# Long convolution, attention, gated MLP and routed experts over eight sequences

A Trainium2 kernel in raw Bass, and a series of changes to it. Each change is traced through the code, then its result is given.

The kernel takes eight sequences of 256 tokens through a long convolution done by Fourier matrices (names A), causal attention with a gated MLP (C and B), a second token mixer with routing and a shared expert (D and S), and then a loop over chunks of routed experts. `turns` makes PE, ACT, DVE and Pool walk one list of part names, `TURN`. A and C parts work on the newest batch, B parts one batch behind and D parts two behind, and `LAST` finishes the final batch. During the turns the PSUM tensor `bank` is mostly divided by use: banks 0 to 3 for attention and MLP, 4 and 5 for A and C, 6 and 7 for D. SP loads `uT` and, in `stack_up`, passes the bf16 parts of queries and keys through DRAM into `stack`. Counted semaphores, waited on through `need` and `wait_ge`, order the work.

## The inputs

The reference program's inputs, by name, type and shape:

~~~text
L0_attn_u: float32 [8, 256, 256]
L0_attn_Wq: float32 [256, 256]
L0_attn_bq: float32 [256]
L0_attn_Wk: float32 [256, 256]
L0_attn_bk: float32 [256]
L0_attn_Wv: float32 [256, 256]
L0_attn_bv: float32 [256]
L0_attn_convq_w: float32 [256, 1, 3]
L0_attn_convq_b: float32 [256]
L0_attn_convk_w: float32 [256, 1, 3]
L0_attn_convk_b: float32 [256]
L0_attn_ssm_kernel: float32 [256, 256]
L0_attn_D_skip: float32 [256]
L0_attn_Wo: float32 [256, 256]
L0_attn_bo: float32 [256]
L0_ffn_ln1_w: float32 [256]
L0_ffn_ln2_w: float32 [256]
L0_ffn_Wq: float32 [256, 256]
L0_ffn_Wk: float32 [256, 256]
L0_ffn_Wv: float32 [256, 256]
L0_ffn_Wo: float32 [256, 256]
L0_ffn_A: float32 [256, 16]
L0_ffn_B: float32 [16, 1024]
L0_ffn_W_in_base: float32 [1024, 256]
L0_ffn_W_up_base: float32 [1024, 256]
L0_ffn_W_down: float32 [256, 1024]
L1_attn_Wq: float32 [256, 256]
L1_attn_Wk: float32 [256, 256]
L1_attn_Wv: float32 [256, 256]
L1_attn_Wo: float32 [256, 256]
L1_ffn_gate_w: float32 [64, 256]
L1_ffn_experts_w1: float32 [64, 176, 256]
L1_ffn_experts_w2: float32 [64, 256, 176]
L1_ffn_shared_gate_up: float32 [704, 256]
L1_ffn_shared_down: float32 [256, 352]
~~~

## The kernel

This version passes the check below. Parts that the changes do not touch are left out, as marked.

~~~python
from contextlib import ExitStack
import numpy as np
import concourse.bass as bass
from concourse import mybir
P = 128
NB, L, D = 8, 256, 256
KT = D // P
TT = L // P
NT = NB * TT
HEADS, HD = 16, 16
PAIR = 2 * HD
GROUPS = P // PAIR
F_MLP = 1024
FT = F_MLP // P
R_MOD = 16
MOD_SCALE = 0.1
E_N, I_N, TOPK = 64, 176, 6
IH = I_N // 2
SH_I = 2 * I_N
SH_TILES = [(0, 128), (128, 128), (256, SH_I - 256)]
PAIRS = NB * L * TOPK
CHUNKS = E_N + (PAIRS - E_N) // P
CAP = P + NB * L
SPARE = CHUNKS - PAIRS // P
X_ROWS = E_N * CAP + (SPARE + 1) * P
XW = D + 8
Y_ROWS = PAIRS + (E_N + SPARE + 1) * P
NFFT = 2 * L
FREQ_TILES = L // P
RING = 6
YG = 4
HEAD = 9
LN_EPS, RMS_EPS = 1e-5, 1e-6
NEG = -1e38
RSQRT_MAGIC = 0x5F3759DF
ROUND = 8388608.0
F32, BF16 = mybir.dt.float32, mybir.dt.bfloat16
I32, U32 = mybir.dt.int32, mybir.dt.uint32
ALU = mybir.AluOpType
ACT = mybir.ActivationFunctionType
AX = mybir.AxisListType.X
VEC = {"bq": 0, "bk": 2, "bv": 4, "cqb": 6, "ckb": 8, "skip": 10, "ln1": 12, "ln2": 14, "cqw": 16, "ckw": 22}
VEC_N = 28
CST = {"ident": 0, "iota": 128, "region": 192, "even": 256, "odd": 257, "chunk": 258, "token": 260}
CST_N = 260 + TT
CSB = {"ident": 0, "ones": 128, "before": 256, "open": 384, "causal": 512}
CSB_N = 640
def constants():
    p = np.arange(P)
    c = np.zeros((P, CST_N), np.float32)
    c[:, 0:128] = np.eye(P)
    c[:, 128:192] = np.arange(E_N)
    c[:, 192:256] = np.arange(E_N) * CAP + P
    c[:, 256] = np.where(p % PAIR < HD, HD ** -0.5, 0)
    c[:, 257] = np.where(p % PAIR < HD, 0, HD ** -0.5)
    c[:, 258] = 2 * p
    c[:, 259] = 2 * p + 1
    c[:, 260:] = (np.arange(TT) * P + p[:, None]) * TOPK
    blank = np.full((E_N + SPARE + 1, P, XW - D), -1, np.float32)
    blank[:, :, 0] = PAIRS + np.arange((E_N + SPARE + 1) * P).reshape(-1, P)
    b = np.zeros((P, CSB_N), np.float32)
    b[:, 0:128] = np.eye(P)
    b[:, 128:256] = 1
    b[:, 256:384] = p[:, None] < p[None, :]
    tri = np.where(p[None, :] <= p[:, None], 0, NEG)
    b[:, 512:640] = tri
    t = np.arange(L)[:, None]
    f = np.arange(L)[None, :]
    w = 2 * np.pi * ((t * f) % NFFT) / NFFT
    re, im = np.cos(w), -np.sin(w)
    sign = 1.0 - 2.0 * (np.arange(L) % 2)
    im_packed = im.copy()
    im_packed[:, 0] = sign
    re_nyq = re[:, :P].copy()
    re_nyq[:, 0] = sign
    fwd = np.concatenate([re, im_packed, im[:, :P], re_nyq], 1)
    fwd = fwd.reshape(KT, P, 6 * P).transpose(1, 0, 2)
    weight = np.where(np.arange(L) == 0, 1.0, 2.0)[:, None] / NFFT
    ire = weight * re.T
    iim = weight * im.T
    iim[0] = sign / NFFT
    inv = np.concatenate([ire, iim], 0).reshape(2 * FREQ_TILES, P, L).transpose(1, 0, 2)
    return {
        "blank": blank, "cst": c, "csb": b.astype(mybir.dt.np(BF16)),
        "fwd": np.ascontiguousarray(fwd, np.float32), "inv": np.ascontiguousarray(inv, np.float32),
    }
def build(nc, d):
    x_rows = nc.dram_tensor("x_rows", (X_ROWS, XW), F32, kind="Internal").ap()
    q_parts = nc.dram_tensor("q_parts", (3, P, KT * L), BF16, kind="Internal").ap()
    k_parts = nc.dram_tensor("k_parts", (5, P, KT * L), BF16, kind="Internal").ap()
    y_rows = nc.dram_tensor("y_rows", (Y_ROWS, D), F32, kind="Internal").ap()
    with ExitStack() as ctx:
        def sb(name, shape, dt=F32):
            return ctx.enter_context(nc.sbuf_tensor(name, shape, dt))
        def sem(name):
            return ctx.enter_context(nc.semaphore(name))
        bank = ctx.enter_context(nc.psum_tensor("bank", [P, 8, 512], F32))
        cst, csb = sb("cst", [P, CST_N]), sb("csb", [P, CSB_N], BF16)
        ident, iota, region = cst[:, 0:128], cst[:, 128:192], cst[:, 192:256]
        even, odd, chunk_no, token_row = cst[:, 256:257], cst[:, 257:258], cst[:, 258:260], cst[:, 260:]
        identb, onesb, beforeb = csb[:, 0:128], csb[:, 128:256], csb[:, 256:384]
        masks = [csb[:, 640 - w:640].rearrange("p (o k) -> p o k", o=1).broadcast_to([P, 4 * P // w, w]) for w in (P, L)]
        vec = sb("vec", [P, VEC_N])
        fwd, inv = sb("fwd", [P, KT, 6 * P]), sb("inv", [P, 2 * FREQ_TILES, L])
        ssm = sb("ssm", [P, KT, D])
        a_w = {n: sb(f"a_w{n}", [P, KT, D]) for n in "qkvo"}
        bo = sb("bo", [P, D])
        b_w = {n: sb(f"b_w{n}", [P, KT, D]) for n in "qkv"}
        b_wo = sb("b_wo", [P, KT, D])
        b_a, b_b = sb("b_a", [P, KT, R_MOD]), sb("b_b", [R_MOD, F_MLP])
        w_in, w_up = sb("w_in", [P, KT, F_MLP]), sb("w_up", [P, KT, F_MLP])
        w_down = sb("w_down", [P, FT, D])
        d_w = {n: sb(f"d_w{n}", [P, KT, D]) for n in "qkvo"}
        gate_w = sb("gate_w", [P, KT, E_N])
        sh_gu = sb("sh_gu", [P, KT, 2 * SH_I])
        sh_dn = sb("sh_dn", [P, len(SH_TILES), D])
        X = sb("X", [P, NT, D])
        TOPW = sb("TOPW", [P, NT, TOPK])
        uT = sb("uT", [P, KT, L])
        q_sb, k_sb = sb("q_sb", [P, KT, L + 2]), sb("k_sb", [P, KT, L + 2])
# ... lines 121 to 143 left out
        UNITS = GROUPS + 2 * GROUPS
# ... lines 145 to 177 left out
        def ring(n, *shape):
            return [again(*shape) for _ in range(n)]
# ... lines 180 to 194 left out
        S = {n: sem(n) for n in (
# ... lines 196 to 203 left out
            "f_ld0 f_ld1 f_ld2 f_ld3 f_st0 f_st1   f_diag f_sum f_r f_out n_varF n_invF").split()}
        def need(eng, name, value):
            if isinstance(value, int) and value <= 0:
                return
            eng.wait_ge(S[name], value)
        def first(b):
            return isinstance(b, int) and b == 0
        def alone(eng):
            if eng.engine == nc.vector.engine:
                eng.memset(spare[:, 0:1], 0.0)
            else:
                eng.tensor_tensor(spare[:, 1:2], ones_row[:, 0:1], ones_row[:, 1:2], ALU.mult).then_inc(S["p_spare"], 1)
        class Chain:
            def __init__(self, eng, name, per):
                self.eng, self.name, self.per, self.k, self.b = eng, name, per, 0, 0
            def start(self, b):
                self.b, self.k = b, 0
            def step(self, ins):
                self.k += 1
                ins.then_inc(S[self.name], 1)
            def wait(self):
                self.eng.wait_ge(S[self.name], self.b * self.per + self.k)
            def link(self, ins):
                self.step(ins)
                self.wait()
        TURN = """A1 A1b D1 u0 A1q A1k D2k A2 u1 D2x D2v u2 A3a D2q u3 D2w A3b A3p u4 D3 t0 u5 D3n A4a u6 D3o D4 A4b u7 A4z
            S0 u8 A5 D4l u9 A5n S1 D4m u10 A5o S2 u11 A6n u12 D4t u13 A6o t1 SD B6a B6c B6b D4k f0 C1 f1 D5 f2 C2 D5p f3 D4w f4 C2v D5h
            f5 f6 f7 C2h B8 D6""".split()
        LAST = "D1 D2k D2x D2v D2q D2w D3 D3n D3o D4 D4l D4m D4t D4k D5 D5p D5h D6 S0 S1 S2 D4w SD".split()
        LAG = {"A": 0, "C": 0, "B": 1, "D": 2}
        STAGE = {"u": "B", "t": "B", "f": "B", "S": "D"}
        def turns(eng, parts):
            def turn(it, order=TURN):
                for name in order:
                    b = it - LAG[STAGE.get(name[0], name[0])]
                    if isinstance(b, int) and not 0 <= b < NB:
                        continue
                    if name in parts:
                        parts[name](b)
            for it in range(3):
                turn(it)
            with eng.Fori(3, NB) as it:
                turn(it)
            turn(NB)
            turn(NB + 1, LAST)
        class Chunk:
            def __init__(self, i, off):
                self.i, self.off, self.no = i, off, i * RING + off
            def slot(self, n):
                return self.off % n
            def before(self, n):
                return self.i * (RING // n) + self.off // n
        def chunk_values(eng, c):
# ... lines 257 to 262 left out
            def step(i, off):
                for lag, work in enumerate(skewed):
                    c = Chunk(i, off - lag)
                    if work and (not isinstance(c.no, int) or 0 <= c.no < CHUNKS):
                        work(c)
# ... lines 268 to 278 left out
        def pair_loop(eng, skewed):
            def step(i, off):
                for lag, work in enumerate(skewed):
                    pair = i * 2 + (off - lag)
                    if work and (not isinstance(pair, int) or 0 <= pair < NT // 2):
                        work(pair, (off - lag) % 2, i + (off - lag) // 2 + 1)
# ... lines 285 to 290 left out
            for off in range(len(skewed) - 1):
                step(NT // 4, off)
        def unit_heads(u):
            if u < GROUPS:
                return [(u, eh, par) for eh in range(KT) for par in range(2)]
            return [((u - GROUPS) // KT, (u - GROUPS) % KT, par) for par in range(2)]
        block = ctx.enter_context(nc.Block())
        def psum(n, a=0, b=512):
            return bank[:, n, a:b]
        def psum3(n):
            return bank[:, n, :].rearrange("p (a b) -> p a b", a=2)
        @block.sync
        def _(sp):
# ... lines 304 to 309 left out
            sp.dma_start(a_w["o"][:], d["a_wo"]).then_inc(S["ld_ssm"], 16)
            for t, n in ((b_wo, "b_wo"), (b_a, "b_a"), *((b_w[n], f"b_w{n}") for n in "qkv")):
                sp.dma_start(t[:], d[n]).then_inc(S["ld_b"], 16)
            for t, n in ((b_b, "b_b"), (w_in, "w_in"), (w_up, "w_up"), (w_down, "w_down")):
                sp.dma_start(t[:], d[n]).then_inc(S["ld_mlp"], 16)
            for n in "qkvo":
                sp.dma_start(d_w[n][:], d[f"d_w{n}"]).then_inc(S["ld_d"], 16)
            sp.dma_start(gate_w[:], d["gate_w"]).then_inc(S["ld_d"], 16)
            sp.dma_start(sh_gu[:], d["sh_gu"]).then_inc(S["ld_d"], 16)
            sp.dma_start(sh_dn[:, 0:2, :], d["sh_dn"][0:256].rearrange("(k p) n -> p k n", p=P)).then_inc(S["ld_d"], 16)
            sp.dma_start(sh_dn[0:SH_I - 256, 2, :], d["sh_dn"][256:SH_I]).then_inc(S["ld_d"], 16)
            def next_uT(b):
                sp.wait_ge(S["a_v"], b)
                n = slice(b, b + 1) if isinstance(b, int) else bass.ds(b, 1)
                sp.dma_start(uT[:], d["uT"][n].rearrange("o p k l -> p (o k) l")).then_inc(S["ld_uT"], 16)
            def stack_up(b):
                def rows(t, a, z):
                    return t[a:z].rearrange("n (e h) c -> (n e) (h c)", e=HD)
                need(sp, "b_third", b * 2 + 1)
                need(sp, "st_q", b * 48)
                sp.dma_start(q_parts.rearrange("n p c -> p n c"), part["q"].rearrange("p n k l -> p n (k l)")).then_inc(S["st_qw"], 16)
                need(sp, "b_third", b * 2 + 2)
                need(sp, "st_k", b * 48)
                for a, n in ((0, 3), (3, 2)):
                    sp.dma_start(k_parts[a:a + n].rearrange("n p c -> p n c"), part["k"][:, 0:n].rearrange("p n k l -> p n (k l)")
                                 ).then_inc(S["st_kw"], 16)
                need(sp, "b_s", b * UNITS)
                for n, t, done, first_rows in (("q", q_parts, 16, (0, 0, 0)), ("k", k_parts, 32, (1, 2, 0))):
                    need(sp, f"st_{n}w", (b + 1) * done)
                    for j, a in enumerate(first_rows):
                        parts = 3 if j < 2 else 2
                        sp.dma_start(stack[n][j * 3 * HD:(j * 3 + parts) * HD].rearrange("p h k l -> p (h k l)"),
                                     rows(t, a, a + parts)).then_inc(S[f"st_{n}"], 16)
            next_uT(1)
            sp.wait_ge(S["set_pool"], 1)
            def blank(rows, at, n):
                sp.dma_start(rows[:, :, 0:D], zeros[:].rearrange("p (o d) -> p o d", o=1).broadcast_to([P, n, D])
                             ).then_inc(S["r_fill"], 16)
                sp.dma_start(rows[:, :, D:XW], d["blank"][at:at + n].rearrange("n p w -> p n w")).then_inc(S["r_fill"], 16)
            blank(x_rows[0:E_N * CAP].rearrange("(e c) d -> c e d", c=CAP)[0:P], 0, E_N)
            blank(x_rows[E_N * CAP:].rearrange("(n p) d -> p n d", p=P), E_N, SPARE + 1)
            stack_up(0)
            with sp.Fori(2, NB) as b:
                next_uT(b)
                stack_up(b - 1)
            stack_up(NB - 1)
            sp.wait_ge(S["r_table"], 1)
            def load(c):
                s = c.slot(RING)
                e, row = chunk_values(sp, c)
                if first(c.no):
                    sp.wait_ge(S["d_scat"], 16 * TT * TOPK * NB)
                need(sp, "m_xT", c.no - (RING - 1))
                need(sp, "m_ids", c.no - (RING - 1))
                sp.dma_start(xc_row[s], x_rows[bass.ds(row, P), :]).then_inc(S[f"m_x{s}"], 16)
                need(sp, "m_h", c.no - (RING - 1))
                sp.dma_start(w1[s], d["e_w1"][bass.ds(e, 1)].rearrange("o p k i -> p (o k) i")).then_inc(S[f"m_w{s}"], 16)
            chunk_loop(sp, [load])
        @block.gpsimd
        def _(pool):
            for t in (q_sb, k_sb):
                pool.memset(t[:, :, 0:2], 0.0)
            pool.memset(v1[:, :, :, HD:HD + 1], 1.0)
# ... lines 373 to 384 left out
            def inverse_root(which):
                m = nrm[which]
                def part(b):
                    need(pool, m["var"], b + 1)
                    pool.tensor_tensor(m["y"][:], m["v"][:], minus_half[:], ALU.pow).then_inc(S[m["inv"]], 1)
                return part
            def C2v(b):
                for i, n in enumerate("qk"):
                    need(pool, "b_second", b * 2 + i + 1)
                    pool.tensor_tensor(part[n][:, 2], rest[n][:], part[n][:, 1], ALU.subtract).then_inc(S["b_third"], 1)
            def C2h(b):
                need(pool, "b_xT", b + 1)
                need(pool, "b_gu", b * FT)
                at = VEC["ln2"]
                pool.tensor_tensor(h2T[:], xnT[:], vec[:, at:at + KT].rearrange("p (k o) -> p k o", o=1).broadcast_to([P, KT, L]),
                                   ALU.mult).then_inc(S["b_h2"], 1)
            def D6(b):
                need(pool, "p_spare", b)
                if first(b):
# ... lines 404 to 406 left out
                for tt in range(TT):
                    for k in range(TOPK):
                        n = tt * TOPK + k
                        pool.indirect_dma_start(x_rows, bass.IndirectOffsetOnAxis(ap=desti[:, n:n + 1].bitcast(U32), axis=0),
                                                x3_row[:, tt, :], None).then_inc(S["d_scat"], 16)
            turns(pool, {"A3p": A3, "C2v": C2v, "C2h": C2h, "D6": D6, "D3n": inverse_root("D"), "A5n": inverse_root("A"), "A6n": inverse_root("R"),
                         "B8": inverse_root("B")})
# ... lines 414 to 427 left out
        def _(pe):
# ... lines 429 to 440 left out
            def turn(out, x):
                return pe.transpose(out, x, ident)
            def turn_tiles(out, x):
# ... lines 444 to 446 left out
                return t
            def A1(b):
                need(pe, "ld_uT", b * 16 + 16)
                if first(b):
                    pe.wait_ge(S["ld_a"], 48)
                need(pe, "b_v_out", b)
                project(psum(4), a_w["q"], uT).then_inc(S["a_q"], 1)
            def A1b(b):
                need(pe, "b_rest", b * 2)
                project(psum(5), a_w["k"], uT).then_inc(S["a_k"], 1)
                need(pe, "a_q_out", b + 1)
                project(psum(4), a_w["v"], uT).then_inc(S["a_v"], 1)
            def A2(b):
                if first(b):
                    pe.wait_ge(S["ld_cst"], 32)
# ... lines 462 to 471 left out
            def forward(part):
                def A3(b):
                    if part == 0:
                        need(pe, "a_kvT_out", b + 1)
                        need(pe, "a_v_out", b + 1)
                    for n in range(part * FREQ_TILES, (part + 1) * FREQ_TILES):
                        for kt in range(KT):
                            mm = pe.matmul(psum(4 + part, (n % 2) * D, (n % 2 + 1) * D), fwd[:, kt, n * P:(n + 1) * P],
                                           kvT[:, kt, :], start=(kt == 0), stop=(kt == KT - 1))
                    mm.then_inc(S["a_X"], 1)
                return A3
            def inverse(dh):
                def A4(b):
                    if dh == 0:
                        need(pe, "a_Y", b + 1)
                    for n in range(2 * FREQ_TILES):
                        y = Yre if n < FREQ_TILES else Yim
                        mm = pe.matmul(psum(4, dh * L, (dh + 1) * L), y[:, n % FREQ_TILES, dh * P:(dh + 1) * P],
                                       inv[:, n, :], start=(n == 0), stop=(n == 2 * FREQ_TILES - 1))
                    mm.then_inc(S["a_y"], 1)
                return A4
            def A5(b):
                need(pe, "a_zq", b + 1)
                by_token(psum(5), z, a_w["o"]).then_inc(S["a_o"], 1)
            def C1(b):
                if first(b):
                    pe.wait_ge(S["ld_b"], 80)
# ... lines 499 to 506 left out
                turn_tiles(psum(5), xn).then_inc(S["b_hT"], 1)
            def C2(b):
                need(pe, "b_h1", b + 1)
                need(pe, "a_z", b + 1)
                project(psum(4), b_w["q"], h1T).then_inc(S["b_q"], 1)
                need(pe, "b_xT", b + 1)
                project(psum(5), b_w["k"], h1T).then_inc(S["b_k"], 1)
            def C2v(b):
                need(pe, "b_rest", b * 2 + 1)
                by_token(psum(4), h1T, b_w["v"]).then_inc(S["b_v"], 1)
            def scores(b, u):
                if u == 0:
                    need(pe, "b_act", b * FT)
                    need(pe, "st_q", (b + 1) * 48)
                    need(pe, "st_k", (b + 1) * 48)
                if u == 1:
                    need(pe, "b_r", b)
                if u >= 2:
                    need(pe, "b_exp", b * UNITS + u - 1)
                n = u % 2
                w = P if u < GROUPS else L
                pe.matmul(bank[:, n, :].rearrange("p (h k) -> p h k", k=w), identb, masks[u >= GROUPS], start=True, stop=False,
                          skip_group_check=True)
                for h, (g, eh, par) in enumerate(unit_heads(u)):
                    mm = pe.matmul(psum(n, h * w, (h + 1) * w), stack["q"][:, 2 * g + par, eh, w - P:w],
                                   stack["k"][:, 2 * g + par, eh, 0:w], start=False, stop=True, skip_group_check=True)
                mm.then_inc(S["b_s"], 1)
            def turn_probs(b, u):
                need(pe, "b_exp", b * UNITS + u + 1)
                if u:
                    need(pe, "b_pT_out", b * UNITS + u)
                for j in range(4):
                    t = turn(psum(2, j * P, (j + 1) * P), prob[:, u % 2, j * P:(j + 1) * P])
                t.then_inc(S["b_pT"], 1)
            def values(b, u):
                need(pe, "b_pT_out", b * UNITS + u + 1)
                if u == 0:
                    need(pe, "b_v_out", b + 1)
                if u == GROUPS:
                    need(pe, "b_att", b * 2 + 1)
                for h, (g, eh, par) in enumerate(unit_heads(u)):
                    head = eh * 8 + 2 * g + par
                    out = psum(3, head * (HD + 1), (head + 1) * (HD + 1))
                    if u < GROUPS:
# ... lines 551 to 556 left out
            def unit(u):
                def part(b):
                    if u < UNITS:
                        scores(b, u)
                    if 1 <= u <= UNITS:
                        turn_probs(b, u - 1)
                    if 2 <= u:
                        values(b, u - 2)
                return part
            def B6a(b):
                need(pe, "b_att", b * 2 + 2)
                turn_tiles(psum(0), att).then_inc(S["b_attT"], 1)
            def B6c(b):
                need(pe, "b_exp", (b + 1) * UNITS)
                need(pe, "b_h2", b + 1)
                for kt in range(KT):
                    pe.matmul(bank[0:R_MOD, 1, L:2 * L], b_a[:, kt, :], h2T[:, kt, :], start=(kt == 0), stop=(kt == KT - 1))
            def B6b(b):
                need(pe, "b_attT_out", b + 1)
                for kt in range(KT):
                    mm = pe.matmul(bank[0:R_MOD, 1, 0:L], woa[:, kt, :], attT[:, kt, :], start=(kt == 0), stop=(kt == KT - 1))
                mm.then_inc(S["b_mod"], 1)
            def mlp(f):
                def part(b):
                    if f == 0 and first(b):
                        pe.wait_ge(S["ld_mlp"], 64)
                    n = (0, 2, 3)[f % 3]
                    cols = slice(f * P, (f + 1) * P)
                    if f >= 3:
                        need(pe, "b_act", b * FT + f - 2)
                    for kt in range(KT):
                        pe.matmul(psum(n, L, 2 * L), w_up[:, kt, cols], h2T[:, kt, :], start=(kt == 0), stop=(kt == KT - 1))
                    for kt in range(KT):
                        pe.matmul(psum(n, 0, L), w_in[:, kt, cols], h2T[:, kt, :], start=(kt == 0), stop=False)
                    if f == 0:
                        need(pe, "b_mh", b + 1)
                    pe.matmul(psum(n, 0, L), b_b[:, cols], mh[:], start=False, stop=True).then_inc(S["b_gu"], 1)
                return part
            def B8(b):
                for tt in range(TT):
                    for f in range(FT):
# ... lines 598 to 601 left out
                mm.then_inc(S["b_dn"], 1)
            def D1(b):
                need(pe, "b_x2", b + 1)
                need(pe, "d_pos", b)
                turn_tiles(psum(6), x2).then_inc(S["d_xT"], 1)
            def D2(b):
                if first(b):
                    pe.wait_ge(S["ld_d"], 128)
                need(pe, "d_xT_out", b + 1)
                need(pe, "d_base", b)
                project(psum(7), d_w["k"], x2T).then_inc(S["d_k_ps"], 1)
            def D2x(b):
                project(psum(6), d_w["v"], x2T).then_inc(S["d_v"], 1)
            def D2q(b):
                need(pe, "d_k_out", b + 1)
                project(psum(7), d_w["q"], x2T).then_inc(S["d_q"], 1)
            def D3(b):
                need(pe, "d_vh", b + 1)
                by_token(psum(6), vh, d_w["o"]).then_inc(S["d_o"], 1)
            def D4(b):
                need(pe, "d_x3", b + 1)
                turn_tiles(psum(7), x3).then_inc(S["d_x3T"], 1)
            def D4l(b):
                need(pe, "d_x3T_out", b + 1)
                need(pe, "d_r", b + 1)
# ... lines 627 to 631 left out
            def shared(n):
                at, w = SH_TILES[n]
                def part(b):
                    if n:
                        need(pe, "d_sact", b * 3 + n)
                    else:
                        need(pe, "d_x3T_out", b + 1)
                    for g in range(2):
                        for kt in range(KT):
                            mm = pe.matmul(bank[0:w, 7, g * L:(g + 1) * L], sh_gu[:, kt, g * SH_I + at:g * SH_I + at + w],
                                           x3T[:, kt, :], start=(kt == 0), stop=(kt == KT - 1))
                    mm.then_inc(S["d_sg"], 1)
                return part
            def D5(b):
                need(pe, "d_mask", b + 1)
                pe.matmul(psum(6, 128, 192), beforeb, mkb[:, 0, :], start=True, stop=False)
                pe.matmul(psum(6, 128, 192), onesb, seen[:], start=False, stop=True)
                pe.matmul(psum(6, 192, 256), beforeb, mkb[:, 1, :], start=True, stop=False)
                pe.matmul(psum(6, 192, 256), onesb, mkb[:, 0, :], start=False, stop=False)
                pe.matmul(psum(6, 192, 256), onesb, seen[:], start=False, stop=True).then_inc(S["d_rank"], 1)
            def SD(b):
                need(pe, "d_sact", b * 3 + 3)
                for tt in range(TT):
                    for n, (_, w) in enumerate(SH_TILES):
                        mm = pe.matmul(psum(7, tt * D, (tt + 1) * D), sact[0:w, n, tt * P:(tt + 1) * P], sh_dn[0:w, n, :],
                                       start=(n == 0), stop=(n == len(SH_TILES) - 1))
                mm.then_inc(S["d_sd"], 1)
            turns(pe, {"A1": A1, "A1b": A1b, "C1": C1, "C2": C2, "C2v": C2v, "A2": A2, "A3a": forward(0), "A3b": forward(1), "A4a": inverse(0), "A4b": inverse(1),
                       "A5": A5, "B6a": B6a, "B6b": B6b, "B6c": B6c, "B8": B8,
                       "D1": D1, "D2k": D2, "D2x": D2x, "D2q": D2q, "D3": D3, "D4": D4, "D4l": D4l, "D5": D5, "SD": SD,
                       **{f"u{u}": unit(u) for u in range(UNITS + 2)}, **{f"f{f}": mlp(f) for f in range(FT)},
                       **{f"S{n}": shared(n) for n in range(3)}})
            pe.wait_ge(S["d_pos"], NB)
            pe.wait_ge(S["d_base"], NB)
            pe.wait_ge(S["d_dest"], NB)
            pe.matmul(psum(6, 0, E_N), onesb, seen[:], start=True, stop=True).then_inc(S["r_tot"], 1)
            pe.wait_ge(S["r_tab"], 1)
            for j in range(4):
                mm = pe.matmul(bank[0:1, 7, :].rearrange("o (c j) -> o c j", j=4)[:, :, j], ctab[:, j:j + 1], ident,
                               start=True, stop=True)
            mm.then_inc(S["r_row"], 1)
            pe.wait_ge(S["r_spot"], 1)
            for k in range(2):
                mm = pe.matmul(psum(6, k * 2 * P, k * 2 * P + P), onesb, spot[:, k, :], start=True, stop=True)
            mm.then_inc(S["r_all"], 1)
            def turn_rows(c):
                s, out = c.slot(RING), psum(c.slot(3))
                need(pe, f"m_x{s}", c.before(RING) * 16 + 16)
# ... lines 680 to 713 left out
        def _(act):
            act.dma_start(vec[:], d["vec"]).then_inc(S["ld_vec"], 16)
            act.dma_start(cst[:], d["cst"]).then_inc(S["ld_cst"], 16)
            act.dma_start(csb[:], d["csb"]).then_inc(S["ld_cst"], 16)
            act.wait_ge(S["ld_a"], 48)
            act.dma_start(X[:], d["u"].rearrange("b (t p) d -> p (b t) d", p=P)).then_inc(S["ld_u"], 16)
            act.dma_start(bo[:], d["bo"]).then_inc(S["ld_u"], 16)
            def column(name, kt):
                return vec[:, VEC[name] + kt:VEC[name] + kt + 1]
            act.wait_ge(S["ld_vec"], 16)
            act.wait_ge(S["set_pool"], 1)
            def biased(*names):
                def part(b):
                    for n, dst, at, bk, used in names:
                        need(act, f"a_{n}", b + 1)
                        need(act, used, b)
                        for eh in range(KT):
                            i = act.activation(dst[:, eh, at:at + L], psum(bk, eh * L, (eh + 1) * L), ACT.Identity,
                                               bias=column("b" + n, eh))
                        i.then_inc(S[f"a_{n}_out"], 1)
                return part
            def A2(b):
                need(act, "a_kvT", b + 1)
                need(act, "b_third", b * 2)
                need(act, "a_X", b * 2)
                act.activation(kvT[:], psum3(5), ACT.Copy).then_inc(S["a_kvT_out"], 1)
            def C1(b):
                need(act, "b_hT", b + 1)
                need(act, "b_v", b)
# ... lines 743 to 746 left out
                act.activation(xnT[:], psum3(5), ACT.Copy).then_inc(S["b_xT"], 1)
            def C2(b):
                for n, bk, scale, left in (("q", 4, HD ** -0.5, 16), ("k", 5, 1.0, 32)):
                    need(act, f"b_{n}", b + 1)
                    need(act, f"st_{n}w", b * left)
                    act.activation(part[n][:, 0], psum3(bk), ACT.Copy, scale=scale).then_inc(S["b_first"], 1)
            def C2v(b):
                for i, n in enumerate("qk"):
                    need(act, "b_rest", b * 2 + i + 1)
# ... lines 756 to 760 left out
            def unit(u):
                def part(b):
                    if u < UNITS:
                        need(act, "b_max", b * UNITS + u + 1)
                        need(act, "b_pT", b * UNITS + u - 1)
                        w = P if u < GROUPS else L
                        for h in range(512 // w):
                            i = act.activation(prob[:, u % 2, h * w:(h + 1) * w], psum(u % 2, h * w, (h + 1) * w), ACT.Exp,
                                               bias=nmx[:, u, h:h + 1])
                        i.then_inc(S["b_exp"], 1)
                    if 1 <= u <= UNITS:
                        need(act, "b_pT", b * UNITS + u)
                        need(act, "b_pv", b * UNITS + u - 2)
                        act.activation(probT[:, (u - 1) % 2, :, :], bank[:, 2, :].rearrange("p (j q) -> p j q", j=4), ACT.Copy
                                       ).then_inc(S["b_pT_out"], 1)
                return part
            def B6a(b):
                need(act, "b_attT", b + 1)
                need(act, "b_mod", b)
                act.activation(attT[:], psum3(0), ACT.Copy).then_inc(S["b_attT_out"], 1)
            def B6b(b):
                need(act, "b_mod", b + 1)
                need(act, "b_mh", b)
                act.activation(th[:], bank[0:R_MOD, 1, 0:L], ACT.Tanh).then_inc(S["b_tanh"], 1)
            def mlp(f):
                def part(b):
                    need(act, "b_gu", b * FT + f + 1)
                    need(act, "b_act", b * FT + f - 1)
                    act.activation(gt[:, f % 2, :], psum((0, 2, 3)[f % 3], 0, L), ACT.Tanh, scale=0.5).then_inc(S["b_gt"], 1)
                return part
            def D1(b):
                need(act, "d_xT", b + 1)
                need(act, "d_q", b)
                act.activation(x2T[:], psum3(6), ACT.Copy).then_inc(S["d_xT_out"], 1)
            def D2(b):
                need(act, "d_k_ps", b + 1)
                need(act, "d_kv", b)
                act.activation(d_k[:], psum3(7), ACT.Copy, scale=float(D) ** 0.5 / L).then_inc(S["d_k_out"], 1)
            def D4(b):
                need(act, "d_x3T", b + 1)
                need(act, "d_sg", b * 3)
                act.activation(x3T[:], psum3(7), ACT.Copy).then_inc(S["d_x3T_out"], 1)
            def D4m(b):
                need(act, "d_max", b + 1)
                for tt in range(TT):
                    i = act.activation(ex[:, tt, :], psum(6, tt * E_N, (tt + 1) * E_N), ACT.Exp, bias=nlg[:, tt:tt + 1])
                i.then_inc(S["d_ex"], 1)
            def shared(n):
                w = SH_TILES[n][1]
                def part(b):
                    need(act, "d_sg", b * 3 + n + 1)
                    need(act, "d_sact", b * 3 + n)
                    act.activation(sgt[0:w, :], bank[0:w, 7, 0:L], ACT.Tanh, scale=0.5).then_inc(S["d_sgt"], 1)
                return part
            turns(act, {"A1": biased(("q", q_sb, 2, 4, "a_qc")), "A1b": biased(("k", k_sb, 2, 5, "a_kc"), ("v", v_sb, 0, 4, "a_kv")),
# ... lines 816 to 824 left out
            def load(c):
                s = c.slot(RING)
                e, _ = chunk_values(act, c)
                need(act, "m_y", c.no - (RING - 1))
                act.dma_start(w2[s], d["e_w2"][bass.ds(e, 1)].rearrange("o p k h -> p (o k) h")).then_inc(S[f"m_w{s}"], 16)
# ... lines 830 to 861 left out
        def _(dve):
# ... lines 863 to 889 left out
                def part(b):
                    if n == "q":
                        ca.start(b)
                        need(dve, "a_x1", b)
                    if n == "k":
                        need(dve, "b_h2", b)
                    need(dve, f"a_{n}_out", b + 1)
                    for eh in range(KT):
                        i = dve.tensor_scalar(dst[:, eh, :], src[:, eh, 2:2 + L], col(f"c{n}w", eh, 3, 2), col(f"c{n}b", eh),
                                              ALU.mult, ALU.add)
                    ca.link(i)
                    for j in (1, 0):
                        for eh in range(KT):
                            i = dve.scalar_tensor_tensor(dst[:, eh, :], src[:, eh, j:j + L], col(f"c{n}w", eh, 3, j),
                                                         dst[:, eh, :], ALU.mult, ALU.add)
                        if j == 1:
                            ca.link(i)
                    i.then_inc(S[f"a_{n}c"], 1)
                    if n == "k":
                        need(dve, "a_kc", b + 1)
                        need(dve, "a_v_out", b + 1)
                        need(dve, "a_kvT", b)
                        dve.tensor_tensor(kv[:], kc[:], v_sb[:], ALU.mult).then_inc(S["a_kv"], 1)
# ... lines 913 to 927 left out
            def A4(b):
# ... lines 929 to 938 left out
                dve.tensor_tensor(z[:], kv[:], qc[:], ALU.mult).then_inc(S["a_zq"], 1)
            def A5(b):
                need(dve, "a_o", b + 1)
                if first(b):
# ... lines 943 to 946 left out
                moments(ca, m).then_inc(S["n_varA"], 1)
            def A5o(b):
                need(dve, "n_invA", b + 1)
                scaled(nrm["A"], [slot(b, tt) for tt in range(TT)]).then_inc(S["a_x1"], 1)
            def A6(b):
# ... lines 952 to 957 left out
                ca.link(i)
                dve.tensor_scalar(nrm["R"]["v"][:], ms[:], RMS_EPS, None, ALU.add).then_inc(S["n_varR"], 1)
            def A6o(b):
                need(dve, "n_invR", b + 1)
                for tt in range(TT):
                    i = dve.tensor_scalar(xn[:, tt, :], slot(b, tt), nrm["R"]["y"][:, tt:tt + 1], None, ALU.mult)
                i.then_inc(S["b_xn"], 1)
            def C1(b):
                if first(b):
                    dve.wait_ge(S["set_woa"], 1)
                    dve.tensor_copy(woa[:], psum(1, 0, KT * R_MOD).rearrange("p (k r) -> p k r", k=KT)).then_inc(S["set_dve"], 1)
            def C2(b):
                for i, (n, bk, scale) in enumerate((("q", 4, HD ** -0.5), ("k", 5, 1.0))):
                    need(dve, "b_first", b * 2 + i + 1)
# ... lines 972 to 974 left out
            def unit(u):
                w = P if u < GROUPS else L
                def part(b):
                    if u == 0:
                        cbn.start(b)
                    need(dve, "b_s", b * UNITS + u + 1)
                    need(dve, "b_exp", (b - 1) * UNITS + u + 1)
                    dve.tensor_reduce(nmx[:, u, 0:512 // w], bank[:, u % 2, :].rearrange("p (h k) -> p h k", k=w), AX, ALU.max,
                                      negate=True).then_inc(S["b_max"], 1)
                return part
            def divide(tt):
                def part(b):
                    need(dve, "b_pv", b * UNITS + (GROUPS, UNITS)[tt])
                    o = psum(3, 0, HEADS * (HD + 1)).rearrange("p (h e) -> p h e", h=HEADS)
                    cbn.link(dve.reciprocal(rec[:, tt, :], o[:, :, HD]))
                    need(dve, "b_x2", b)
                    dve.tensor_tensor(att[:, tt, :].rearrange("p (h e) -> p h e", h=HEADS), o[:, :, 0:HD],
                                      rec[:, tt, :].rearrange("p (h o) -> p h o", o=1).broadcast_to([P, HEADS, HD]),
                                      ALU.mult).then_inc(S["b_att"], 1)
# ... lines 994 to 999 left out
            def mlp(f):
                def part(b):
                    n = (0, 2, 3)[f % 3]
                    if f == 0:
                        need(dve, "b_dn", b)
                    need(dve, "b_gt", b * FT + f + 1)
                    cbn.link(dve.scalar_tensor_tensor(gs[:, f % 2, :], gt[:, f % 2, :], 1.0, psum(n, 0, L), ALU.add, ALU.mult))
                    dve.scalar_tensor_tensor(actT[:, f, :], gs[:, f % 2, :], 0.5, psum(n, L, 2 * L), ALU.mult, ALU.mult
                                             ).then_inc(S["b_act"], 1)
                return part
            def B8(b):
                need(dve, "b_dn", b + 1)
                m = nrm["B"]
# ... lines 1013 to 1020 left out
                scaled(m, [x2[:, tt, :] for tt in range(TT)]).then_inc(S["b_x2"], 1)
            def D2(b):
                cd.start(b)
                need(dve, "d_x3", b)
# ... lines 1025 to 1030 left out
                cd.link(i)
            def D2w(b):
                need(dve, "d_q", b + 1)
                need(dve, "d_o", b)
                dve.tensor_tensor(vh[:], psum3(7), d_cs[:], ALU.mult).then_inc(S["d_vh"], 1)
            def D3(b):
                need(dve, "d_o", b + 1)
                need(dve, "b_x2", b + 1)
# ... lines 1039 to 1041 left out
                moments(cd, m).then_inc(S["n_varD"], 1)
            def D3o(b):
                need(dve, "n_invD", b + 1)
                need(dve, "d_scat", b * 16 * TT * TOPK)
                need(dve, "d_base", b)
                scaled(nrm["D"], [x3[:, tt, :] for tt in range(TT)]).then_inc(S["d_x3"], 1)
            def D4m(b):
                need(dve, "d_lg", b + 1)
                alone(dve)
                for tt in range(TT):
                    i = dve.max(lg8[:, tt, :], psum(6, tt * E_N, (tt + 1) * E_N))
                cd.link(i)
                dve.tensor_scalar(nlg[:], lg8[:, :, 0], -1.0, None, ALU.mult).then_inc(S["d_max"], 1)
            def D4t(b):
                need(dve, "d_ex", b + 1)
                alone(dve)
# ... lines 1058 to 1064 left out
                cd.link(dve.tensor_copy(idxf[:], top8i[:]))
            def D4k(b):
                for k in range(TOPK):
                    for tt in range(TT):
# ... lines 1069 to 1075 left out
                i.then_inc(S["d_mask"], 1)
            def D4w(b):
                cd.link(dve.tensor_reduce(wsum[:], top8[:, :, 0:TOPK], AX, ALU.add))
                cd.link(dve.reciprocal(wrec[:], wsum[:]))
                cd.step(dve.tensor_tensor(slots(TOPW, b), top8[:, :, 0:TOPK],
                                          wrec[:].rearrange("p (t o) -> p t o", o=1).broadcast_to([P, TT, TOPK]), ALU.mult))
            def shared(n):
                w = SH_TILES[n][1]
                def part(b):
                    need(dve, "d_sgt", b * 3 + n + 1)
                    cd.link(dve.scalar_tensor_tensor(sgs[0:w, :], sgt[0:w, :], 1.0, bank[0:w, 7, 0:L], ALU.add, ALU.mult))
                    if n == 0:
                        need(dve, "d_sd", b)
                    dve.scalar_tensor_tensor(sact[0:w, n, :], sgs[0:w, :], 0.5, bank[0:w, 7, L:2 * L], ALU.mult, ALU.mult
                                             ).then_inc(S["d_sact"], 1)
                return part
# ... lines 1092 to 1110 left out
            def SD(b):
                need(dve, "d_sd", b + 1)
                for tt in range(TT):
                    i = dve.tensor_tensor(slot(b, tt), psum(7, tt * D, (tt + 1) * D), x3[:, tt, :], ALU.add)
                i.then_inc(S["d_base"], 1)
# ... lines 1116 to 1185 left out
    def tiles(a, p=P):
        return np.ascontiguousarray(a.reshape(-1, p, a.shape[-1]).swapaxes(0, 1))
    def transposed(name):
        return tiles(x[name].T)
    def channel(name):
        return x[name].reshape(KT, P, -1).swapaxes(0, 1).reshape(P, -1)
# ... lines 1192 to 1213 left out
def kernel(**inputs):
# ... lines 1215 to 1219 left out
    d = {n: nc.dram_tensor(f"in_{n}", a.shape, mybir.dt.from_np(a.dtype), kind="ExternalInput").ap() for n, a in arrays.items()}
    d["out"] = nc.dram_tensor("out", (NB, L, D), F32, kind="ExternalOutput").ap()
# ... lines 1222 to 1225 left out
~~~

## The check

Each version is built for the chip and then run in the instruction-level simulator with its race detector on. The run must end, and the outputs must be finite and agree with the reference within bounds. A version can fail by a data race (a PSUM bank conflict among them), a semaphore race, a deadlock, NaN or inf, wrong values, a read of memory that it has not written, or a refusal by the build. The simulator fills memory that was never written with NaN and refuses most reads of bytes that still belong to an earlier tile.

## Change 1, to the kernel above

~~~diff
--- before.py
+++ after.py
@@ -226,10 +226,10 @@
             def link(self, ins):
                 self.step(ins)
                 self.wait()
-        TURN = """A1 A1b D1 u0 A1q A1k D2k A2 u1 D2x D2v u2 A3a D2q u3 D2w A3b A3p u4 D3 t0 u5 D3n A4a u6 D3o D4 A4b u7 A4z
-            S0 u8 A5 D4l u9 A5n S1 D4m u10 A5o S2 u11 A6n u12 D4t u13 A6o t1 SD B6a B6c B6b D4k f0 C1 f1 D5 f2 C2 D5p f3 D4w f4 C2v D5h
-            f5 f6 f7 C2h B8 D6""".split()
-        LAST = "D1 D2k D2x D2v D2q D2w D3 D3n D3o D4 D4l D4m D4t D4k D5 D5p D5h D6 S0 S1 S2 D4w SD".split()
+        TURN = """A1 A1b D1 A1q u0 D2k A1k u1 D2x A2 u2 D2v A3a u3 A3b u4 A3p D2q D2w u5 t0 D3 u6 D3n A4a u7 D3o D4 A4b A4z
+            u8 S0 u9 A5 u10 A5n D4l S1 u11 A5o D4m S2 A6n u12 SDa u13 t1 A6o D4t SDb SD B6a C1 B6c B6b f0 D4k f1 C2 f2 D5 f3 D5p C2v
+            f4 D4w D5h f5 f6 f7 C2h B8 D6""".split()
+        LAST = "D1 D2k D2x D2v D2q D2w D3 D3n D3o D4 D4l D4m D4t D4k D5 D5p D5h D6 S0 S1 S2 D4w SDa SDb SD".split()
         LAG = {"A": 0, "C": 0, "B": 1, "D": 2}
         STAGE = {"u": "B", "t": "B", "f": "B", "S": "D"}
         def turns(eng, parts):
~~~

The change reorders the parts in `TURN`, and adds the names `SDa` and `SDb` to both `TURN` and `LAST`. Two things are to be checked: whether every semaphore wait in the new order is met by work that no engine has queued behind that wait, and whether each part that writes a bank of `bank` still does so only after the earlier contents have been read.

`turns` hands every engine the same list and runs a name only under `if name in parts`, so a wait whose increment stands at an earlier name closes no circle. `D2q` now follows `A3p`; it waits on `d_k_out`, which belongs to the earlier `D2k`, and `D2w`, which waits on `d_q`, still comes after it. `t0` stands after `u5`, where `unit(5)` issues the fourth `values` call that `divide(0)` counts with `GROUPS` = 4, and before `u6`, where `values(b, 4)` needs `b_att`. `D4k` precedes `D5`; `S0`, `S1`, `S2` precede `SD`. PE's table holds `SD` but neither `SDa` nor `SDb`, so PE issues both halves at `SD`. The names of A and C, and those of D and S, keep their old order among themselves, and of the B names only `t0` moves, behind `u5`. These waits look back.

Bank 7 goes from `D2k` to `D2q` by `d_k_out`, from `D4` to `S0` by `d_x3T_out`, to `S1`, `S2`, `SD` by `d_sact` at `b * 3` plus 1, 2, 3, and to the next `D2k` by `d_base`. `C2` takes bank 4 after `a_z` and bank 5 after `b_xT`; `C2v` waits on `b_rest`, the next `A1` on `b_v_out`. These guards are counts, and the reorder leaves each in its part.

Verdict: it passes the check.

Result: the version passed the check.

## Change 2, to the kernel above

~~~diff
--- before.py
+++ after.py
@@ -43,8 +43,8 @@
 VEC_N = 28
 CST = {"ident": 0, "iota": 128, "region": 192, "even": 256, "odd": 257, "chunk": 258, "token": 260}
 CST_N = 260 + TT
-CSB = {"ident": 0, "ones": 128, "before": 256, "open": 384, "causal": 512}
-CSB_N = 640
+CSB = {"ident": 0, "ones": 128, "before": 256, "mask": 384}
+CSB_N = 384 + 4 * P
 def constants():
     p = np.arange(P)
     c = np.zeros((P, CST_N), np.float32)
@@ -63,7 +63,8 @@
     b[:, 128:256] = 1
     b[:, 256:384] = p[:, None] < p[None, :]
     tri = np.where(p[None, :] <= p[:, None], 0, NEG)
-    b[:, 512:640] = tri
+    for n in range(4):
+        b[:, 384 + 128 * n:512 + 128 * n] = tri
     t = np.arange(L)[:, None]
     f = np.arange(L)[None, :]
     w = 2 * np.pi * ((t * f) % NFFT) / NFFT
@@ -99,7 +100,7 @@
         ident, iota, region = cst[:, 0:128], cst[:, 128:192], cst[:, 192:256]
         even, odd, chunk_no, token_row = cst[:, 256:257], cst[:, 257:258], cst[:, 258:260], cst[:, 260:]
         identb, onesb, beforeb = csb[:, 0:128], csb[:, 128:256], csb[:, 256:384]
-        masks = [csb[:, 640 - w:640].rearrange("p (o k) -> p o k", o=1).broadcast_to([P, 4 * P // w, w]) for w in (P, L)]
+        mask = csb[:, 384:384 + 4 * P]
         vec = sb("vec", [P, VEC_N])
         fwd, inv = sb("fwd", [P, KT, 6 * P]), sb("inv", [P, 2 * FREQ_TILES, L])
         ssm = sb("ssm", [P, KT, D])
@@ -525,11 +526,12 @@
                     need(pe, "b_exp", b * UNITS + u - 1)
                 n = u % 2
                 w = P if u < GROUPS else L
-                pe.matmul(bank[:, n, :].rearrange("p (h k) -> p h k", k=w), identb, masks[u >= GROUPS], start=True, stop=False,
-                          skip_group_check=True)
-                for h, (g, eh, par) in enumerate(unit_heads(u)):
-                    mm = pe.matmul(psum(n, h * w, (h + 1) * w), stack["q"][:, 2 * g + par, eh, w - P:w],
-                                   stack["k"][:, 2 * g + par, eh, 0:w], start=False, stop=True, skip_group_check=True)
+                heads = unit_heads(u)
+                for h, (g, eh, par) in enumerate(heads):
+                    pe.matmul(psum(n, h * w, (h + 1) * w), stack["q"][:, 2 * g + par, eh, w - P:w], stack["k"][:, 2 * g + par, eh, 0:w],
+                              start=True, stop=False, skip_group_check=True)
+                mm = pe.matmul(bank[:, n, :].rearrange("p (h k) -> p h k", k=w)[:, :, w - P:w], identb,
+                               mask[:, 0:len(heads) * P].rearrange("p (h k) -> p h k", k=P), start=False, stop=True, skip_group_check=True)
                 mm.then_inc(S["b_s"], 1)
             def turn_probs(b, u):
                 need(pe, "b_exp", b * UNITS + u + 1)
~~~

The change stores four copies of the triangular mask in `csb`, and makes `scores` issue the head matmuls first, each with `start=True`, and one mask matmul last. Two things are to be checked: whether the written-bits of every head's columns in bank `n` are still set when the mask matmul accumulates, and whether the `w - P:w` columns are the only ones that need masking.

With `w` = 128, `scores` issues four head matmuls into columns 0:128, 128:256, 256:384 and 384:512 of bank `n`, each with `start=True`. The PSUM page of the Trainium skill says that such a matmul clears the written-bits of the whole 2 KiB bank on the quadrants it writes, leaving the data. Each head writes 128 partitions, so it clears the bits of every head before it. After the fourth, only columns 384:512 have bits set.

The mask matmul then covers all 512 columns with `start=False`. Where a bit is clear it overwrites. Heads 0, 1 and 2 lose their scores and hold just 0 or `NEG`; only head 3 gets score plus mask. With `w` = 256, head 0 loses columns 128:256 in the same way. `ACT.Exp` turns the flattened rows of `w` = 128 into uniform weights over the allowed keys, so the attention output is wrong.

The second place is right: for `w` = 256 the queries are 128:256, all keys 0:128 are allowed, and the triangle belongs on columns 128:256 alone.

Verdict: it gives wrong values.

Result: the version gave wrong values.

~~~text
output 0 (8, 256, 256): relative error 7.125e-02 (under 2e-2 is asked for); farthest at (1, 45, 50): -0.36221256852149963 for -0.9462296962738037
~~~

## Change 3, to the kernel above

This one passes the check and is taken as given; a later change starts from it.

~~~diff
--- before.py
+++ after.py
@@ -43,8 +43,8 @@
 VEC_N = 28
 CST = {"ident": 0, "iota": 128, "region": 192, "even": 256, "odd": 257, "chunk": 258, "token": 260}
 CST_N = 260 + TT
-CSB = {"ident": 0, "ones": 128, "before": 256, "open": 384, "causal": 512}
-CSB_N = 640
+CSB = {"ident": 0, "ones": 128, "before": 256, "mask": 384}
+CSB_N = 384 + 4 * P
 def constants():
     p = np.arange(P)
     c = np.zeros((P, CST_N), np.float32)
~~~

## Change 4, on top of change 1

~~~diff
--- before.py
+++ after.py
@@ -325,18 +325,23 @@
             def stack_up(b):
                 def rows(t, a, z):
                     return t[a:z].rearrange("n (e h) c -> (n e) (h c)", e=HD)
-                need(sp, "b_third", b * 2 + 1)
-                need(sp, "st_q", b * 48)
+                def value(v):
+                    return v if isinstance(v, int) else sp.snap(v)
+                last = isinstance(b, int) and b == NB - 1
+                following = None if last else value(b + 1)
+                queries, keys = value(b * 2 + 1), value(b * 2 + 2)
+                left = {"q": value(b * 16 + 16), "k": value(b * 32 + 32)}
+                if not last:
+                    next_uT(following)
+                need(sp, "b_third", queries)
                 sp.dma_start(q_parts.rearrange("n p c -> p n c"), part["q"].rearrange("p n k l -> p n (k l)")).then_inc(S["st_qw"], 16)
-                need(sp, "b_third", b * 2 + 2)
-                need(sp, "st_k", b * 48)
+                need(sp, "b_third", keys)
                 for a, n in ((0, 3), (3, 2)):
                     sp.dma_start(k_parts[a:a + n].rearrange("n p c -> p n c"), part["k"][:, 0:n].rearrange("p n k l -> p n (k l)")
                                  ).then_inc(S["st_kw"], 16)
-                need(sp, "b_s", b * UNITS)
-                for n, t, done, first_rows in (("q", q_parts, 16, (0, 0, 0)), ("k", k_parts, 32, (1, 2, 0))):
-                    need(sp, f"st_{n}w", (b + 1) * done)
-                    for j, a in enumerate(first_rows):
+                for n, t, first_parts in (("q", q_parts, (0, 0, 0)), ("k", k_parts, (1, 2, 0))):
+                    need(sp, f"st_{n}w", left[n])
+                    for j, a in enumerate(first_parts):
                         parts = 3 if j < 2 else 2
                         sp.dma_start(stack[n][j * 3 * HD:(j * 3 + parts) * HD].rearrange("p h k l -> p (h k l)"),
                                      rows(t, a, a + parts)).then_inc(S[f"st_{n}"], 16)
@@ -348,10 +353,8 @@
                 sp.dma_start(rows[:, :, D:XW], d["blank"][at:at + n].rearrange("n p w -> p n w")).then_inc(S["r_fill"], 16)
             blank(x_rows[0:E_N * CAP].rearrange("(e c) d -> c e d", c=CAP)[0:P], 0, E_N)
             blank(x_rows[E_N * CAP:].rearrange("(n p) d -> p n d", p=P), E_N, SPARE + 1)
-            stack_up(0)
-            with sp.Fori(2, NB) as b:
-                next_uT(b)
-                stack_up(b - 1)
+            with sp.Fori(1, NB - 1) as b:
+                stack_up(b)
             stack_up(NB - 1)
             sp.wait_ge(S["r_table"], 1)
             def load(c):
@@ -649,16 +652,19 @@
                 pe.matmul(psum(6, 192, 256), beforeb, mkb[:, 1, :], start=True, stop=False)
                 pe.matmul(psum(6, 192, 256), onesb, mkb[:, 0, :], start=False, stop=False)
                 pe.matmul(psum(6, 192, 256), onesb, seen[:], start=False, stop=True).then_inc(S["d_rank"], 1)
-            def SD(b):
-                need(pe, "d_sact", b * 3 + 3)
-                for tt in range(TT):
+            def shared_out(tt):
+                def part(b):
+                    if tt == 0:
+                        need(pe, "d_sact", b * 3 + 3)
                     for n, (_, w) in enumerate(SH_TILES):
                         mm = pe.matmul(psum(7, tt * D, (tt + 1) * D), sact[0:w, n, tt * P:(tt + 1) * P], sh_dn[0:w, n, :],
                                        start=(n == 0), stop=(n == len(SH_TILES) - 1))
-                mm.then_inc(S["d_sd"], 1)
+                    if tt == TT - 1:
+                        mm.then_inc(S["d_sd"], 1)
+                return part
             turns(pe, {"A1": A1, "A1b": A1b, "C1": C1, "C2": C2, "C2v": C2v, "A2": A2, "A3a": forward(0), "A3b": forward(1), "A4a": inverse(0), "A4b": inverse(1),
                        "A5": A5, "B6a": B6a, "B6b": B6b, "B6c": B6c, "B8": B8,
-                       "D1": D1, "D2k": D2, "D2x": D2x, "D2q": D2q, "D3": D3, "D4": D4, "D4l": D4l, "D5": D5, "SD": SD,
+                       "D1": D1, "D2k": D2, "D2x": D2x, "D2q": D2q, "D3": D3, "D4": D4, "D4l": D4l, "D5": D5, "SDa": shared_out(0), "SDb": shared_out(1),
                        **{f"u{u}": unit(u) for u in range(UNITS + 2)}, **{f"f{f}": mlp(f) for f in range(FT)},
                        **{f"S{n}": shared(n) for n in range(3)}})
             pe.wait_ge(S["d_pos"], NB)
~~~

The change moves `next_uT` into `stack_up`, drops its waits on `st_q`, `st_k` and `b_s`, replaces `stack_up(0)` and the loop with `Fori(1, NB - 1)`, and splits PE's `SD` into `SDa` and `SDb`. Two things are to be checked: whether remaining waits order rewrites of `q_parts`, `k_parts` and `stack` after their readers, and whether every batch's `stack` load is issued before `scores` needs it.

Pool's `C2v` waits on `b_second`, ACT's on `b_rest`, DVE's `C2` on `b_first`, ACT's `C2` on `b_q`. PE's `C2(b)` raises `b_q` after `u0` to `u11` of batch b-1, and `u0` waited for `st_q` and `st_k` at 48b. Matmuls complete in program order, says the TensorE page of the Trainium skill. So `b_third` at 2b+1 covers the three dropped waits, and the rewrites stay ordered.

The calls are now `stack_up(b)` for b = 1 to 6 and `stack_up(NB - 1)`; batch 0 has none. SP runs `next_uT(1)`, the blanks, then trip b = 1: `next_uT(2)` passes once `a_v` is 2, and SP waits for `b_third` ≥ 3. Batch 0 gave 2; the third needs Pool's `C2v(1)`, hence PE's `C2(1)`. In turn 1 PE issues `A1`, `A1b`, then `u0` of batch 0, which asks `st_q` for 48 and finds 0. `C2(1)` is queued behind it. PE waits on a load nobody issues, Pool on PE, SP on Pool.

`st_qw` would also be short in that trip, 16 against 32, but its wait stands behind `b_third`.

Verdict: it deadlocks.

Result: the version deadlocked.

~~~text
DeadlockException: Deadlock detected!
simulate(): machine quiescent with 21 timeline(s) still parked — deadlock:
  core 0 I-102: parked on SemWait { wait: SyncWait { sync_type: semaphore, id: 154, ant_name: Some("b_third"), wait_mode: sem_ge_reg, wait_value: None, wait_reg: Some("SP_tmp_99") }, receive_overhead_ns: 0 }
  core 0 I-3048: parked on SemWait { wait: SyncWait { sync_type: semaphore, id: 161, ant_name: Some("b_max"), wait_mode: sem_ge_imm, wait_value: Some(1), wait_reg: None }, receive_overhead_ns: 8 }
  core 0 I-3049: parked on DeviceAcquire { device: Engine { engine: Activation, component: WAIT_STAGE }, role: OTHER, parts: DeviceParts { mask: 65535, mode: 0 } }
  core 0 I-3050: parked on DeviceAcquire { device: Engine { engine: Activation, component: WAIT_STAGE }, role: OTHER, parts: DeviceParts { mask: 65535, mode: 0 } }
[cut]
~~~

## Change 5, on top of change 3

~~~diff
--- before.py
+++ after.py
@@ -99,7 +99,7 @@
         ident, iota, region = cst[:, 0:128], cst[:, 128:192], cst[:, 192:256]
         even, odd, chunk_no, token_row = cst[:, 256:257], cst[:, 257:258], cst[:, 258:260], cst[:, 260:]
         identb, onesb, beforeb = csb[:, 0:128], csb[:, 128:256], csb[:, 256:384]
-        masks = [csb[:, 640 - w:640].rearrange("p (o k) -> p o k", o=1).broadcast_to([P, 4 * P // w, w]) for w in (P, L)]
+        mask = csb[:, 384:384 + 4 * P]
         vec = sb("vec", [P, VEC_N])
         fwd, inv = sb("fwd", [P, KT, 6 * P]), sb("inv", [P, 2 * FREQ_TILES, L])
         ssm = sb("ssm", [P, KT, D])
@@ -525,11 +525,12 @@
                     need(pe, "b_exp", b * UNITS + u - 1)
                 n = u % 2
                 w = P if u < GROUPS else L
-                pe.matmul(bank[:, n, :].rearrange("p (h k) -> p h k", k=w), identb, masks[u >= GROUPS], start=True, stop=False,
-                          skip_group_check=True)
-                for h, (g, eh, par) in enumerate(unit_heads(u)):
-                    mm = pe.matmul(psum(n, h * w, (h + 1) * w), stack["q"][:, 2 * g + par, eh, w - P:w],
-                                   stack["k"][:, 2 * g + par, eh, 0:w], start=False, stop=True, skip_group_check=True)
+                heads = unit_heads(u)
+                for h, (g, eh, par) in enumerate(heads):
+                    pe.matmul(psum(n, h * w, (h + 1) * w), stack["q"][:, 2 * g + par, eh, w - P:w], stack["k"][:, 2 * g + par, eh, 0:w],
+                              start=True, stop=False, skip_group_check=True)
+                mm = pe.matmul(bank[:, n, :].rearrange("p (h k) -> p h k", k=w)[:, :, w - P:w], identb,
+                               mask[:, 0:len(heads) * P].rearrange("p (h k) -> p h k", k=P), start=False, stop=True, skip_group_check=True)
                 mm.then_inc(S["b_s"], 1)
             def turn_probs(b, u):
                 need(pe, "b_exp", b * UNITS + u + 1)
~~~

The change replaces `masks` with a 512-column `mask` slice of `csb`, and makes `scores` run the head matmuls first with `start=True` and one mask matmul last. Two things are to be checked: whether `constants` puts the triangle in every 128-column block of `mask` that `scores` reads, and whether every head's written-bits in bank `n` are still set when the mask matmul accumulates.

`constants` fills a zero array of 896 columns, and its only triangle is `b[:, 512:640] = tri`. `mask` is `csb[:, 384:896]`, so its four 128-column blocks are zero, triangle, zero, zero. With `w` = 128 the mask matmul reads all four blocks and needs a triangle in each; with `w` = 256 it reads the first two. Heads 0, 2 and 3 of the first kind and head 0 of the second get no mask.

Every head matmul has `start=True`. By the PSUM page of the Trainium skill this clears the written-bits of the whole bank on all quadrants written, so after the last head only its own columns have bits set. The mask matmul with `start=False` overwrites the rest: for `w` = 128, heads 0 and 2 become all zeros, head 1 becomes the bare triangle, and head 3 keeps scores with future keys open.

Both faults meet in that one matmul, and either alone spoils the scores. The bits are lost before it, since the head matmuls are issued ahead of it. `ACT.Exp` then weighs keys wrongly, and the output values are wrong.

Verdict: it gives wrong values.

Result: the version gave wrong values.

~~~text
output 0 (8, 256, 256): relative error 7.574e-02 (under 2e-2 is asked for); farthest at (7, 9, 160): 1.6279507875442505 for 0.9052219390869141
~~~
